# A change to a kernel

A Trainium2 kernel in raw Bass. Each change is traced through the code before it is run; then its result is given, and at the end why.

## The inputs

From the reference program:

~~~python
kernel_name = 'mk_gnn_resnorm_d2_gnn_r8_e57a64'
~~~

The reference program's inputs, by name, type and shape:

~~~text
x: float32 [12500, 64]
src: int32 [400000]
dst: int32 [400000]
L0_gnn_W1: float32 [128, 64]
L0_gnn_b1: float32 [64]
L0_gnn_W2: float32 [64, 64]
L0_gnn_b2: float32 [64]
L1_gnn_W: float32 [64, 256]
L1_gnn_att_src: float32 [1, 4, 64]
L1_gnn_att_dst: float32 [1, 4, 64]
L1_gnn_bias: float32 [64]
~~~

## The kernel

This version passes the check below. Parts that the changes do not touch are left out, as marked.

~~~python
import concourse.bass as bass
from concourse import mybir
from contextlib import ExitStack
N, E, D, H = 12500, 400000, 64, 4
P = 128
NB = -(-N // P)
LAST = N - (NB - 1) * P
TG = 8
GE = TG * P
GS = 8
TS = TG * GS
NT = E // P
NG = -(-E // GE)
NS = -(-NG // GS)
G = NS * GS
T = G * TG
EP = T * P
XW = D + 1 + H
UW = H * (D + 1)
YW = UW + H + 1
BIG = 2.0 ** 100
STEPS = G + NB - 1
AHEAD = 2 * GS - 1
PAST = AHEAD + 1
BF = 3 * D
PADNODE = 1000000
NC = -(-NT // P)
RL = NT - (NC - 1) * P
NU = -(-NC // 4)
NCH = 7
BC = NB // NCH
PAIRS = NB // 2
FOURS = -(-NB // 4)
XCUT = [0, 32, 64, NB]
QCUT = [0, 32, 64, 80, NB]
EPS = 1e-5
def build(nc, x, src, dst, W1, b1, W2, b2, W, att_src, att_dst, bias, out, q_dram, x_dram, srcT_dram,
          dstT_dram, dst_dram):
    f32, i32, bf16 = mybir.dt.float32, mybir.dt.int32, mybir.dt.bfloat16
    ALU, ACT, AX = mybir.AluOpType, mybir.ActivationFunctionType, mybir.AxisListType
    ds = bass.ds
    ctx = ExitStack()
    with ctx:
        def sb(name, shape, dt=f32):
            return ctx.enter_context(nc.sbuf_tensor(name, shape, dt))
        def sem(name):
            return ctx.enter_context(nc.semaphore(name))
# ... lines 48 to 50 left out
        S = sb("S", [P, 4 * TG, P], bf16)
        ST = sb("ST", [P, TG, P], bf16)
        Y = sb("Y", [P, TG, YW])
# ... lines 54 to 57 left out
        rowF = rowA[0:32, :]
        idx = sb("idx", [P, 2, TS], i32)
        dstc = sb("dstc", [P, 2, TS])
        edgeM = sb("edgeM", [P, 2 * TS, H])
        edgeE = sb("edgeE", [P, 2 * TS, H + 1])
        edgeA = sb("edgeA", [P, TG, 32])
        ident = sb("ident", [P, P])
# ... lines 65 to 73 left out
        zz = sb("zz", [P, 2, TG, H])
        lz = sb("lz", [P, 2, TG, H])
        dw = sb("dw", [P, TG, H])
        nz = sb("nz", [P, 3, H])
        mnew = sb("mnew", [P, H])
        warm = sb("warm", [P, 2])
        dd = sb("dd", [P, 2, H])
        ee = sb("ee", [P, 2, H])
        Tm = sb("Tm", [P, H, D + 1])
        usum = Tm[:, 0, 0:D]
        wsb = rowA[:, 0:H * D]
        attb = rowA[:, H * D:3 * H * D].rearrange("p (a c) -> p a c", a=2)
# ... lines 86 to 99 left out
        pu = ctx.enter_context(nc.psum_tensor("pu", [P, 2 * 512], f32))
        ps = [ctx.enter_context(nc.psum_tensor(f"ps{i}", [P, 512], f32)) for i in range(6)]
        ps += [pu[:, 0:512], pu[:, 512:1024]]
        iotas = [ps[3][:, 0:P], ps[5][:, 0:P]]
        wb = ps[1][:, 0:TG * H].rearrange("p (t h) -> p t h", h=H)
        x0 = state[:, 0:NB * D].rearrange("p (b d) -> p b d", d=D)
        pq = state[:, NB * D:4 * NB * D].bitcast(bf16).rearrange("p (x b k d) -> p x b k d", x=2, k=3, d=D)
        acc = state[:, :].rearrange("p (b h d) -> p b h d", h=H, d=D + 1)
        g0 = big[:, 0:TS * BF].bitcast(bf16).rearrange("p (t k d) -> p t k d", k=3, d=D)
        g0r = big[:, 0:TS * BF].bitcast(bf16).rearrange("p (t d) -> p t d", d=BF)
        g1 = big[:, 0:2 * TS * XW].rearrange("p (t d) -> p t d", d=XW)
        h1 = Yf[:, 0:TG * D].rearrange("p (t d) -> p t d", d=D)
        az1 = Yf[:, TG * D:2 * TG * D].rearrange("p (t d) -> p t d", d=D)
# ... lines 113 to 115 left out
        h1T = rowA[:, 0:4 * P].rearrange("p (t e) -> p t e", e=P)
        Sf = S[:, 2 * TG:4 * TG, :].rearrange("p t n -> p (t n)").bitcast(f32).rearrange("p (t n) -> p t n", n=P)
        rows_i = big[:, 0:NC * P].bitcast(i32)
        rows_f = big[:, NC * P:2 * NC * P]
        srcT = big[:, 2 * NC * P:2 * NC * P + T].bitcast(i32)
        dstT = big[:, 2 * NC * P + T:2 * NC * P + 2 * T]
        ln_t = [big[:, c * BC * D:(c + 1) * BC * D].rearrange("p (b d) -> p b d", d=D) for c in range(2)]
        spare = 2 * NC * P + 2 * T
        stT = [big[0:D + 1, spare + 4 * P * k:spare + 4 * P * (k + 1)] for k in range(2)]
        res = [big[:, spare + 4 * P * k:spare + 4 * P * (k + 1)] for k in range(2, 4)]
        xT = [rowA[:, 0:BC // 2 * P], rowX[:, 0:BC // 2 * P]]
        o2 = [Yf[:, k * 512:(k + 1) * 512] for k in range(4)]
        names = "idb b2 b2in load clr wf pad cst idn b_ld bt rows_in rf rt rc q_out t_out d_out".split()
        s = {n: sem("s_" + n) for n in names}
        idx_in = [sem("idx_in0"), sem("idx_in1")]
        dst_in = [sem("dst_in0"), sem("dst_in1")]
        gath = [[sem(f"gath{l}{p}") for p in range(2)] for l in range(2)]
        row_in = sem("row_in")
        fredge_flatd = sem("fredge_flatd")
        gdone = sem("gdone")
        LAGS = [{"rel": 0, "S": 0, "stp0": 0, "stp1": 0, "sts0": 0, "sts1": 0, "z0": 0, "z1": 0, "az0": 0,
                 "az1": 0, "h0": 1, "h1": 1, "htp": 1, "hts": 1, "z2": 1, "az2": 1,
                 "h2": 2, "hi": 2, "rest": 2, "mid": 2, "lo": 3, "U": 3, "us": 4, "acc": 4},
                {"rel": 0, "S": 0, "stp": 0, "sts": 0, "ad": 0, "adx": 1, "zz": 1,
                 "lz": 1, "dw": 1, "w": 1, "sf0": 1, "sf1": 2, "y0": 2, "y1": 2, "U0": 2, "U1": 2, "nz": 3,
                 "nl": 3, "np": 3, "mnew": 3, "dd": 3, "e": 3, "mb": 3, "tm": 3, "old": 3, "acc": 4}]
        L = [{n: sem(f"l{l}_{n}") for n in LAGS[l]} for l in range(2)]
        class Turn:
            def __init__(self, eng, l, sn, r=0, b=0, tail=-1):
                self.eng, self.l, self.sn, self.r, self.b, self.tail = eng, l, sn, r, b, tail
                self.values = {}
            def has(self, lag):
                return lag > self.tail
            def after(self, stage, back):
                if back not in self.values:
                    value = self.sn + (PAST + 1 - back)
                    self.values[back] = value if isinstance(value, int) else self.eng.snap(value)
                self.eng.wait_ge(L[self.l][stage], self.values[back])
        class Past:
            def __init__(self, eng, name, n, top):
                self.eng, self.top = eng, top
                self.regs = [eng.alloc_register(f"{name}{j}") for j in range(n)]
                for x in self.regs:
                    eng.reg_mov(x, 0)
            def back(self, n):
                return self.eng.snap(self.regs[n - 1], min_val=0, max_val=self.top)
            def push(self, value):
                for a, b in zip(self.regs[::-1], self.regs[-2::-1]):
                    self.eng.reg_mov(a, b)
                self.eng.reg_mov(self.regs[0], value)
        def tails(eng, l, turn):
            for k in range(4):
                turn(Turn(eng, l, STEPS + k, tail=k))
        def prime(eng, l, names):
            for n in names.split():
                eng.sem_inc(L[l][n], PAST - LAGS[l][n])
# ... lines 172 to 187 left out
        def supers(eng, body):
            with eng.Fori(0, NS // 2) as q:
                body(q * 2, q, 0)
                body(q * 2 + 1, q, 1)
            if NS % 2:
                body(NS - 1, NS // 2, 0)
        def apart(eng):
            eng.sem_inc(idle, 1)
        def steps(eng, l, i, first, turn):
            apart(eng)
            with eng.Fori(0, GS) as r:
                g = i * GS + r
                b0 = eng.snap(first, min_val=0, max_val=NB - 1)
                b1 = eng.value_load(Bt[0:1, ds(g + (AHEAD + 1), 1)], min_val=0, max_val=NB - 1)
                with eng.Fori(b0, b1 + 1) as b:
                    turn(Turn(eng, l, eng.snap(g + b), r, b))
                eng.reg_mov(first, b1)
        def first_block(eng, name):
            first = eng.alloc_register(name)
            eng.reg_mov(first, eng.value_load(Bt[0:1, AHEAD:AHEAD + 1], min_val=0, max_val=NB - 1))
            return first
        @block.sync
        def _(sp):
# ... lines 211 to 222 left out
            for h in range(2):
                sp.dma_start(wsb[h * D:(h + 1) * D, :], W[:, :]).then_inc(s["load"], 16)
            sp.dma_start(biasb[:, :], bias.rearrange("(a d) -> a d", a=1).to_broadcast([P, D])).then_inc(s["load"], 16)
            sp.dma_start(attb[:, 0, :], att_src.rearrange("a h d -> a (h d)").to_broadcast([P, H * D])
                         ).then_inc(s["load"], 16)
            sp.dma_start(attb[:, 1, :], att_dst.rearrange("a h d -> a (h d)").to_broadcast([P, H * D])
                         ).then_inc(s["load"], 16)
            sp.dma_start(dst_dram[0:E].rearrange("(a c) -> a c", a=16),
# ... lines 231 to 234 left out
            def q_chunk(k):
                sp.wait_ge(tab0["v"], -(-QCUT[k + 1] // 4))
                sp.dma_start(q_dram.rearrange("(b p) d -> p b d", p=P)[:, QCUT[k]:QCUT[k + 1], :],
                             pq[:, 1, QCUT[k]:QCUT[k + 1], :, :].rearrange("p b k d -> p b (k d)")
                             ).then_inc(s["q_out"], 16)
# ... lines 240 to 250 left out
            for l in range(2):
                def chunk(i, q, half):
                    sp.wait_ge(gdone, i + (l * NS + 1))
                    sp.dma_start(idx[:, half, :], srcT_dram[:, ds(i * TS, TS)]).then_inc(idx_in[half], 16)
                    sp.wait_ge(fredge_flatd, i + (l * NS + 1))
                    sp.dma_start(dstc[:, half, :], dstT_dram[:, ds(i * TS, TS)]).then_inc(dst_in[half], 16)
                    if l:
                        sp.wait_ge(sgv, i * 4 + 1)
                        for h in range(H):
                            sp.dma_start(rowD[h * GS:(h + 1) * GS, :],
                                         dst_dram[ds(i * (GS * GE), GS * GE)].rearrange("(g e) -> g e", g=GS)
                                         ).then_inc(row_in, 16)
# ... lines 263 to 265 left out
                if l == 0:
                    for c in range(NCH):
                        sp.wait_ge(x1_ok, c + 1)
                        sp.wait_ge(tab1["v"], c + 1)
                        sp.dma_start(x_dram.rearrange("(b p) d -> p b d", p=P)[:, c * BC:(c + 1) * BC, :],
                                     x1[:, c * BC:(c + 1) * BC, :]).then_inc(x_out, 16)
            sp.wait_ge(L[1]["y1"], STEPS + PAST)
            for h in range(H):
                sp.dma_start(wf[(h % 2) * D:(h % 2 + 1) * D, h // 2, :], W[:, h * D:(h + 1) * D]
# ... lines 275 to 283 left out
        def _(pool):
# ... lines 285 to 292 left out
            for l in range(2):
# ... lines 294 to 299 left out
                def gathers(i, q, half):
                    n = q + 1 + (0 if l == 0 else (NS - NS // 2 if half == 0 else NS // 2))
                    pool.wait_ge(idx_in[half], n * 16)
                    def steps_before(r):
                        gone = pool.value_load(Bt[0:1, ds(i * GS + r, 1)], min_val=0, max_val=NB - 1)
                        return pool.snap(i * GS + gone + (r + PAST - AHEAD))
                    free = steps_before(0)
                    for r in range(GS):
                        pool.wait_ge(L[l]["y1" if l else "z1"], free)
                        apart(pool)
                        for t in range(r * TG, r * TG + TG):
                            o = (g1 if l else g0r)[:, half * TS + t, :]
                            nc.gpsimd.indirect_dma_start(
                                o, None, x_dram if l else q_dram,
# ... lines 314 to 319 left out
        def _(dve):
            v = nc.vector
            count = [0]
            def link(ins):
                count[0] += 1
                ins.then_inc(vch, 1)
                dve.wait_ge(vch, count[0])
# ... lines 327 to 348 left out
            def rows(k):
                dve.wait_ge(s["rows_in"], 32 * (k + 1))
                if k:
                    dve.wait_ge(s["rt"], NU)
                link(v.tensor_copy(rows_f[:, 0:(NC - 1) * P], rows_i[:, 0:(NC - 1) * P]))
                v.tensor_copy(rows_f[0:RL, (NC - 1) * P:NC * P],
                              rows_i[0:RL, (NC - 1) * P:NC * P]).then_inc(s["rf"], 1)
            def weights():
                dve.wait_ge(s["load"], 8 * 16)
                for k in range(2):
                    link(v.tensor_tensor(attb[:, k, :], attb[:, k, :], wsb[:, :], ALU.mult))
                    for u in range(2):
                        link(v.tensor_reduce(va2[u * D:(u + 1) * D, (u * 2 + k) * H:(u * 2 + k + 1) * H],
                                             attb[u * D:(u + 1) * D, k, :].rearrange("p (h d) -> p h d", h=H),
                                             AX.X, ALU.add))
                link(v.tensor_copy(b2r[:, 1, :].rearrange("p (t d) -> p t d", d=D),
                                   b2r[:, 0:1, 0:D].to_broadcast([1, TG, D])))
                link(v.tensor_copy(b2p[:, 0, :], b2r[:, 1, :]))
                link(v.tensor_tensor(b2r[:, 1, :], b2r[:, 1, :], b2p[:, 0, :], ALU.subtract))
                link(v.tensor_copy(b2p[:, 1, :], b2r[:, 1, :]))
                v.tensor_tensor(b2p[:, 2, :], b2r[:, 1, :], b2p[:, 1, :], ALU.subtract).then_inc(s["b2"], 1)
            def four(ap, n):
                return ap[:, 0:n * P].rearrange("p (b x d) -> p x b d", x=2, d=D)
# ... lines 372 to 374 left out
                    dve.wait_ge(tab0["p0"], k + 1)
                    if k >= 2:
                        dve.wait_ge(tab0["v"], k - 1)
                    v.tensor_tensor(four(res[k % 2], n), four(ps[5 + k % 2 * 2], n), pq[:, :, k * 4:k * 4 + n, 0, :],
                                    ALU.subtract).then_inc(tab0["r"], 1)
                if k:
                    n = min(4, NB - (k - 1) * 4)
                    dve.wait_ge(tab0["p1"], k)
                    v.tensor_tensor(pq[:, :, k * 4 - 4:k * 4 - 4 + n, 2, :], four(res[(k - 1) % 2], n),
                                    pq[:, :, k * 4 - 4:k * 4 - 4 + n, 1, :], ALU.subtract).then_inc(tab0["v"], 1)
                if k == 6:
                    rows(0)
                if k == 12:
                    weights()
                if k == 15:
                    rows(1)
            def hv(ap, h):
                return ap[:, h * 4:(h + 1) * 4, :]
            def onehot(k, half, buf):
                k.after("S", 1)
                v.tensor_scalar(rel[:, :], dstc[:, half, ds(k.r * TG, TG)], blk[:, ds(k.b, 1)], None,
                                ALU.subtract).then_inc(L[k.l]["rel"], 1)
                k.after("rel", 0)
                v.tensor_tensor(S[:, ds(buf, TG), :], iotas[k.l][:, :].unsqueeze(1).to_broadcast([P, TG, P]),
                                rel[:, :].unsqueeze(2).to_broadcast([P, TG, P]),
                                ALU.is_equal).then_inc(L[k.l]["S"], 1)
            blocks = Past(dve, "block", 4, NB - 1)
            def turn0(half):
                m = L[0]
                def turn(k):
                    if k.has(4):
                        k.after("U", 4)
                        k.after("acc", 5)
                        v.tensor_reduce(usum[:, :], ps[6][:, 0:BF].rearrange("p (k d) -> p d k", k=3),
                                        AX.X, ALU.add).then_inc(m["us"], 1)
                    if k.has(3):
                        k.after("mid", 3)
                        v.tensor_tensor(h2p[:, 2, :], h2, h2p[:, 1, :], ALU.subtract).then_inc(m["lo"], 1)
                    if k.has(0):
                        onehot(k, half, (k.sn % 4) * TG)
                    elif k.has(3):
                        k.after("lo", 3)
                    if k.has(4):
                        b = blocks.back(4 - max(k.tail, 0))
                        k.after("us", 4)
                        v.tensor_tensor(x0[:, ds(b, 1), :], x0[:, ds(b, 1), :], usum[:, :].unsqueeze(1),
                                        ALU.add).then_inc(m["acc"], 1)
                    if k.has(1):
                        for h in range(2):
                            k.after(f"az{h}", 1)
                            v.tensor_tensor(hv(h1, h), ps[4 + h][:, 0:256].rearrange("p (t d) -> p t d", d=D),
                                            hv(az1, h), ALU.max).then_inc(m[f"h{h}"], 1)
                    if k.has(2):
                        k.after("az2", 2)
                        v.tensor_tensor(h2, ps[7][:, :], az2, ALU.max).then_inc(m["h2"], 1)
                        k.after("hi", 2)
                        v.tensor_tensor(h2, h2, h2p[:, 0, :], ALU.subtract).then_inc(m["rest"], 1)
                    if k.has(0):
                        blocks.push(k.b)
                return turn
            first0 = first_block(dve, "first0")
            def steps0(i, q, half):
                dve.wait_ge(dst_in[half], (q + 1) * 16)
                steps(dve, 0, i, first0, turn0(half))
                dve.sem_inc(fredge_flatd, 1)
            prime(dve, 0, "rel S h0 h1 h2 rest lo us acc")
            dve.sem_inc(fredge_flatd, 2)
            for n in (2, 4, 5, 6, 7):
# ... lines 443 to 448 left out
            tails(dve, 0, turn0(0))
            dve.wait_ge(L[0]["acc"], STEPS + PAST)
            link(v.memset(x1[:, :, D:D + 1], 1.0))
            def chunk_of(ap, c):
                return ap[:, c * BC:(c + 1) * BC]
            def centre(y, c, base):
                mm = mean[:, c * BC:(c + 1) * BC]
                link(v.tensor_reduce(mm, y, AX.X, ALU.add))
                link(v.tensor_scalar(mm, mm, 1.0 / D, None, ALU.mult))
                v.tensor_tensor(y, y, mm.unsqueeze(2).to_broadcast([P, BC, D]), ALU.subtract).then_inc(centred, 1)
            def spreads(c, base):
                vv = var[:, c * BC:(c + 1) * BC]
                dve.wait_ge(squared, base + c + 1)
                link(v.tensor_reduce(vv, ln_t[c % 2], AX.X, ALU.add))
                v.tensor_scalar(vv, vv, 1.0 / D, EPS, ALU.mult, ALU.add).then_inc(spread, 1)
            def scale(y, c, base):
                vv = var[:, c * BC:(c + 1) * BC]
                dve.wait_ge(rooted, base + c + 1)
                link(v.reciprocal(vv, vv))
                v.tensor_tensor(y, y, vv.unsqueeze(2).to_broadcast([P, BC, D]), ALU.mult).then_inc(normed, 1)
            def logits(c):
                dve.wait_ge(tab1["m"], c + 1)
                po = ps[6 + c % 2][:, 0:BC * 2 * H].rearrange("p (b e) -> p b e", e=2 * H)
                v.tensor_copy(adst[:, c * BC:(c + 1) * BC, :], po[:, :, H:2 * H])
                v.tensor_copy(x1[:, c * BC:(c + 1) * BC, D + 1:XW], po[:, :, 0:H]).then_inc(tab1["v"], 1)
# ... lines 474 to 487 left out
            link(v.tensor_tensor(adp[:, :, 2, :], Mx[:, :, :], adp[:, :, 1, :], ALU.subtract))
            link(v.tensor_tensor(Mx[:, :, :], x1[:, :, D + 1:XW], adst[:, :, :], ALU.add))
            link(v.scalar_tensor_tensor(Mx[:, :, :], Mx[:, :, :], 0.2, Mx[:, :, :], ALU.mult, ALU.max))
            for h in range(H):
                link(v.tensor_copy(acc[:, :, h, :], x1[:, :, 0:D + 1]))
            dve.wait_ge(x_out, 16 * NCH)
            link(v.tensor_tensor(x1[:, :, 0:D], x1[:, :, 0:D], biasb.unsqueeze(1).to_broadcast([P, NB, D]), ALU.add))
            link(v.memset(S[:, :, :], 0.0))
            link(v.tensor_copy(iotas[1][:, :], iotas[0][:, :]))
            link(v.memset(rowR[:, 0:1], -BIG))
            link(v.memset(rowR[:, GE:GE + 1], -BIG))
            link(v.memset(ps[2][:, :], 0.0))
            link(v.memset(ps[6][:, :], 0.0))
            link(v.memset(ps[7][:, :], 0.0))
            link(v.memset(Y[:, :, :], 0.0))
            link(v.memset(mnew[:, :], 0.0))
            link(v.memset(warm[:, :], 0.0))
            link(v.memset(wb[:, :, :], 0.0))
            link(v.memset(Tm[:, :, :], 0.0))
            prime(dve, 1, "rel S adx zz lz dw y0 y1 nz nl np mnew dd old acc")
            dve.sem_inc(clean, 1)
            def maxima(i, q, half):
                def lk(n, ins):
                    ins.then_inc(dvs, 1)
                    dve.wait_ge(dvs, i * 8 + n)
                dve.wait_ge(gath[1][half], q * (16 * TS) + 16 * TS)
                dve.sem_inc(gdone, 1)
                gt = g1[:, half * TS:(half + 1) * TS, D + 1:XW].rearrange("p (g j) h -> p j h g", j=TG)
                for h in range(H):
                    a = v.tensor_copy(edgeA[:, :, h * GS:(h + 1) * GS], gt[:, :, h, :])
                a.then_inc(sgv, 1)
                dve.wait_ge(row_in, i * (16 * H) + 16 * H)
                lk(1, v.tensor_tensor(rowR[:, 1:GE], rowD[:, 1:GE], rowD[:, 0:GE - 1], ALU.not_equal))
                lk(2, v.tensor_scalar(rowR[:, 1:GE], rowR[:, 1:GE], -BIG, None, ALU.mult))
                dve.wait_ge(sgp, i * 2 + 1)
                for h in range(2):
                    lk(3 + h, v.tensor_tensor_scan(rowF[:, h * 512:h * 512 + 512],
                                                   rowR[:, h * 512:h * 512 + 512], ps[3 + h][0:32, :],
                                                   -BIG if h == 0 else rowF[:, 511:512], ALU.add, ALU.max))
                rowM = rowD[:, :].bitcast(f32)
                v.tensor_tensor_scan(rowM[:, ::-1], rowR[:, 1:GE + 1][:, ::-1], rowF[:, ::-1],
                                     -BIG, ALU.add, ALU.max).then_inc(sgv, 1)
                dve.wait_ge(sgv, i * 4 + 3)
                v.tensor_scalar(rowF[0:GS, :], rowR[0:GS, 1:GE + 1], -1.0, None, ALU.is_lt).then_inc(sgv, 1)
                dve.wait_ge(sgp, i * 2 + 2)
                own = ds(half * TS, TS)
                pm = ps[3][:, 0:TG * 32].rearrange("p (j h g) -> p j h g", j=TG, h=H)
                for h in range(H):
                    a = v.tensor_copy(edgeM[:, own, h].rearrange("p (g j) -> p j g", j=TG), pm[:, :, h, :])
                lk(5, a)
                fl = ps[3][:, 256:256 + TG * GS].rearrange("p (j g) -> p j g", j=TG)
                lk(6, v.tensor_copy(edgeE[:, own, H].rearrange("p (g j) -> p j g", j=TG), fl))
                lk(7, v.tensor_tensor(edgeE[:, own, 0:H], edgeM[:, own, :],
                                      edgeE[:, own, H:H + 1].to_broadcast([P, TS, H]), ALU.mult))
                lk(8, v.tensor_scalar(edgeE[:, own, H].rearrange("p (g j) -> p j g", j=TG), fl, BIG, None,
                                      ALU.mult))
                dve.sem_inc(sgv, 1)
            tiles = Past(dve, "tile", 2, 2 * TS - TG)
            blocks1 = Past(dve, "blk", 4, NB - 1)
            def weigh(k, h, at):
                k.after(f"U{h}", 3)
                rows = slice(h * 4, h * 4 + 4)
                v.tensor_tensor(Y[:, rows, 0:UW].rearrange("p t (h d) -> p t h d", h=H),
                                g1[:, ds(at + h * 4, 4), 0:D + 1].unsqueeze(2).to_broadcast([P, 4, H, D + 1]),
                                wb[:, rows, :].unsqueeze(3).to_broadcast([P, 4, H, D + 1]),
                                ALU.mult).then_inc(L[1][f"y{h}"], 1)
            def turn1(half):
                m = L[1]
                def turn(k):
                    t = max(k.tail, 0)
                    if k.has(2):
                        at = tiles.back(2 - t)
                        k.after("w", 2)
                        weigh(k, 0, at)
                    if k.has(4):
                        ab = acc[:, ds(blocks1.back(4 - t), 1), :, :].rearrange("p b h d -> p (b h) d")
                        k.after("old", 4)
                        k.after("tm", 4)
                        v.tensor_tensor(ab, ab, Tm[:, :, :], ALU.add).then_inc(m["acc"], 1)
                    if k.has(1):
                        here = tiles.back(1)
                        zf = zz[:, :, :, :].rearrange("p a t h -> p (a t h)")
                        k.after("ad", 1)
                        v.tensor_reduce(adx[:, :, :],
                                        ps[2][:, 0:TG * 3 * H].rearrange("p (t k h) -> p t h k", k=3, h=H),
                                        AX.X, ALU.add).then_inc(m["adx"], 1)
                    if k.has(3):
                        b = blocks1.back(3 - t)
                        mb = Mx[:, ds(b, 1), :]
                        ends = pu[:, ds(((k.sn + 1) % 2) * 512, YW)]
                        k.after("U1", 3)
                        v.tensor_tensor(nz[:, 0:1, :], ends[:, UW:UW + H].unsqueeze(1), adst[:, ds(b, 1), :],
                                        ALU.add).then_inc(m["nz"], 1)
                    if k.has(1):
                        k.after("adx", 1)
                        v.tensor_tensor(zz[:, 0], g1[:, ds(here, TG), D + 1:XW], adx[:, :, :], ALU.add)
                        v.tensor_tensor(zz[:, 1], edgeM[:, ds(here, TG), :], adx[:, :, :], ALU.add
                                        ).then_inc(m["zz"], 1)
                    if k.has(3):
                        k.after("nz", 3)
                        v.scalar_tensor_tensor(nz[:, 1, :], nz[:, 0, :], 0.2, nz[:, 0, :], ALU.mult, ALU.max
                                               ).then_inc(m["nl"], 1)
                    if k.has(1):
                        k.after("zz", 1)
                        v.scalar_tensor_tensor(lz[:, :, :, :].rearrange("p a t h -> p (a t h)"), zf, 0.2, zf,
                                               ALU.mult, ALU.max).then_inc(m["lz"], 1)
                    if k.has(3):
                        k.after("nl", 3)
                        v.scalar_tensor_tensor(nz[:, 2, :], ends[:, UW + H:YW].to_broadcast([P, H]), -BIG,
                                               nz[:, 1, :], ALU.add, ALU.add).then_inc(m["np"], 1)
                    if k.has(1):
                        k.after("lz", 1)
                        v.tensor_tensor(dw[:, :, :], lz[:, 0], lz[:, 1], ALU.subtract).then_inc(m["dw"], 1)
                    if k.has(3):
                        k.after("np", 3)
                        v.tensor_tensor(mnew[:, :].unsqueeze(1), nz[:, 2:3, :], mb, ALU.max
                                        ).then_inc(m["mnew"], 1)
                        k.after("mnew", 3)
                        v.tensor_tensor(dd[:, 0:1, :], mb, mnew[:, :].unsqueeze(1), ALU.subtract)
                        v.tensor_tensor(dd[:, 1, :], nz[:, 2, :], mnew[:, :], ALU.subtract).then_inc(m["dd"], 1)
                    if k.has(0):
                        k.after("sf1", 2)
                        onehot(k, half, (k.sn % 2) * TG)
                    if k.has(2):
                        weigh(k, 1, at)
                    if k.has(3):
                        ab = acc[:, ds(b, 1), :, :].rearrange("p b h d -> p (b h) d")
                        k.after("e", 3)
                        v.tensor_tensor(ab, ab, ee[:, 0, :].unsqueeze(2).to_broadcast([P, H, D + 1]), ALU.mult
                                        ).then_inc(m["old"], 1)
                    if k.has(0):
                        tiles.push(k.r * TG + half * TS)
                        blocks1.push(k.b)
                return turn
            first1 = first_block(dve, "first1")
            def steps1(i, q, half):
                maxima(i, q, half)
                dve.wait_ge(dst_in[half], (q + 1 + (NS - NS // 2 if half == 0 else NS // 2)) * 16)
                steps(dve, 1, i, first1, turn1(half))
                dve.sem_inc(fredge_flatd, 1)
            supers(dve, steps1)
            tails(dve, 1, turn1(0))
            dve.wait_ge(L[1]["acc"], STEPS + PAST)
            link(v.tensor_scalar(Mx[:, :, :], acc[:, :, :, D], 1e-16, None, ALU.add))
            link(v.reciprocal(Mx[:, :, :], Mx[:, :, :]))
            link(v.tensor_scalar(Mx[:, :, :], Mx[:, :, :], 1.0 / H, None, ALU.mult))
            def heads(j):
                if j >= 4:
                    dve.wait_ge(fin["tp"], j - 3)
                v.tensor_tensor(o2[j % 4].rearrange("p (b h d) -> p b h d", b=2, h=H), acc[:, j * 2:j * 2 + 2, :, 0:D],
                                Mx[:, j * 2:j * 2 + 2, :].unsqueeze(3).to_broadcast([P, 2, H, D]), ALU.mult
                                ).then_inc(fin["st"], 1)
            def residual(g):
                n = min(8, NB - g * 8)
                dve.wait_ge(fin["m"], g * 4 + n // 2)
                v.tensor_tensor(x1[:, g * 8:g * 8 + n, 0:D], x1[:, g * 8:g * 8 + n, 0:D],
                                ps[6 + g % 2][:, 0:n * D].rearrange("p (b d) -> p b d", d=D), ALU.add
                                ).then_inc(fin["v"], 1)
            ready_at = {(c * BC + BC - 1) // 8 * 4 + 5: c for c in range(NCH)}
            for j in range(-2, max(ready_at) + 3):
                if j + 2 < PAIRS:
                    heads(j + 2)
# ... lines 650 to 661 left out
        def _(pe):
            t_ = nc.tensor
            pe.wait_ge(s["idn"], 2)
            def index_rows(k, q):
                pe.wait_ge(s["rf"], k + 1)
                u = k * NU + q
                if u >= 2:
                    pe.wait_ge(s["rc"], u - 1)
                for c in range(q * 4, min(q * 4 + 4, NC)):
                    n = P if c < NC - 1 else RL
                    last = t_.transpose(ps[u % 2][:, c % 4 * P:c % 4 * P + n], rows_f[0:n, c * P:c * P + P],
                                        ident[0:n, 0:n])
                last.then_inc(s["rt"], 1)
# ... lines 675 to 698 left out
            pe.wait_ge(s["bt"], 2)
            def transposes(k, buf):
                k.after("S", 0)
                hot = S[:, ds(buf, TG), :]
                for h in range(2):
                    k.after(f"sts{h}", 1)
                    o = ps[h][:, 0:2 * P].bitcast(bf16)
                    for t in range(4):
                        last = t_.transpose(o[:, t * P:t * P + P], hot[:, h * 4 + t, :], identb[:, :])
                    last.then_inc(L[k.l][f"stp{h}"], 1)
            def turn0(half):
                m = L[0]
                def turn(k):
                    if k.has(3):
                        buf = ((k.sn + 1) % 4) * TG
                        hot = S[:, ds(buf, TG), :]
                        k.after("lo", 3)
                        k.after("us", 4)
                        for t in range(TG):
                            last = t_.matmul(ps[6][:, 0:BF].rearrange("p (k d) -> p k d", k=3), hot[:, t, :],
                                             h2p[:, :, t * D:t * D + D], start=(t == 0), stop=(t == TG - 1))
                        last.then_inc(m["U"], 1)
                    if k.has(0):
                        transposes(k, (k.sn % 4) * TG)
                    if k.has(1):
                        k.after("hts", 2)
                        for h in range(2):
                            k.after(f"h{h}", 1)
                            for j in range(2):
                                last = t_.transpose(ps[2][:, (h * 2 + j) * P:(h * 2 + j) * P + P],
                                                    h1[:, h * 4 + 2 * j:h * 4 + 2 * j + 2, :]
                                                    .rearrange("p t d -> p (t d)"), ident[:, :])
                        last.then_inc(m["htp"], 1)
                    if k.has(0):
                        for h in range(2):
                            k.after(f"sts{h}", 0)
                            for j in range(3):
                                t_.matmul(ps[4 + h][:, 0:256], identb[:, :],
                                          g0[:, ds(k.r * TG + (half * TS + 4 * h), 4), j, :], start=(j == 0),
                                          stop=False, skip_group_check=True)
                            for t in range(4):
                                for j in range(3):
                                    last = t_.matmul(ps[4 + h][:, t * D:t * D + D], ST[:, h * 4 + t, :],
                                                     pq[:, 0, ds(k.b, 1), j, :], start=False,
                                                     stop=(t == 3 and j == 2), skip_group_check=True)
                            last.then_inc(m[f"z{h}"], 1)
                    if k.has(1):
                        k.after("h2", 2)
                        t_.matmul(ps[7][:, :], onesb[:, :], b2q[:, :], start=True, stop=False,
                                  skip_group_check=True)
                        k.after("hts", 1)
                        for j in range(4):
                            last = t_.matmul(ps[7][:, j * P:j * P + P], h1T[:, j, :], w2d[:, :], start=False,
                                             stop=(j == 3), skip_group_check=True)
                        last.then_inc(m["z2"], 1)
                return turn
            first0 = first_block(pe, "pe_first0")
            def steps0(i, q, half):
                pe.wait_ge(gath[0][half], q * (16 * TS) + 16 * TS)
                pe.sem_inc(gdone, 1)
                steps(pe, 0, i, first0, turn0(half))
# ... lines 760 to 799 left out
            def sums(k, h):
                k.after(f"sf{h}", 2)
                k.after(f"y{h}", 2)
                bank = pu[:, ds((k.sn % 2) * 512, YW)]
                for t in range(h * 4, h * 4 + 4):
                    last = t_.matmul(bank, Sf[:, t, :], Y[:, t, :], start=(t == 0),
                                     stop=(t == 7))
                last.then_inc(L[1][f"U{h}"], 1)
            def turn(k):
                if k.has(2):
                    k.after("tm", 4)
                    sums(k, 0)
                if k.has(0):
                    k.after("S", 0)
                    k.after("sts", 1)
                    o = ps[0][:, :].bitcast(bf16)
                    hot = S[:, ds((k.sn % 2) * TG, TG), :]
                    for t in range(TG):
                        last = t_.transpose(o[:, t * P:t * P + P], hot[:, t, :], identb[:, :])
                    last.then_inc(L[1]["stp"], 1)
                if k.has(2):
                    sums(k, 1)
                if k.has(0):
                    dests = adp[:, ds(k.b, 1), :, :].rearrange("p b k h -> p (b k h)")
                    k.after("adx", 1)
                    k.after("sts", 0)
                    for t in range(TG):
                        last = t_.matmul(ps[2][:, t * 3 * H:(t + 1) * 3 * H], ST[:, t, :], dests,
                                         start=True, stop=True)
                    last.then_inc(L[1]["ad"], 1)
            first1 = first_block(pe, "pe_first1")
            def steps1(i, q, half):
                turns(i)
                steps(pe, 1, i, first1, turn)
# ... lines 834 to 857 left out
        def _(act):
# ... lines 859 to 862 left out
            def rows(k):
                a = (src, dst)[k]
                if k:
                    act.wait_ge(s["rf"], 1)
                act.dma_start(rows_i[:, 0:(NC - 1) * P].rearrange("p (c e) -> p c e", e=P),
                              a[0:(NC - 1) * P * P].rearrange("(c p e) -> p c e", p=P, e=P)
                              ).then_inc(s["rows_in"], 16)
                act.dma_start(rows_i[0:RL, (NC - 1) * P:NC * P],
                              a[(NC - 1) * P * P:E].rearrange("(p e) -> p e", e=P)).then_inc(s["rows_in"], 16)
            def index_rows(k, q):
                act.wait_ge(s["rt"], k * NU + q + 1)
                n = min(4 * P, NT - q * 4 * P)
                a_.copy((srcT, dstT)[k][:, q * 4 * P:q * 4 * P + n], ps[(k * NU + q) % 2][:, 0:n]
                        ).then_inc(s["rc"], 1)
            def four(ap, n):
                return ap[:, 0:n * P].rearrange("p (b x d) -> p x b d", x=2, d=D)
            for k in range(FOURS + 2):
                if k < FOURS:
                    n = min(4, NB - k * 4)
                    act.wait_ge(tab0["tp"], k + 1)
                    if k >= 2:
                        act.wait_ge(tab0["m"], k - 1)
                    a_.copy(stT[k % 2][0:D, 0:n * P], ps[4 + k % 2 * 2][0:D, 0:n * P]).then_inc(tab0["tc"], 1)
                if 1 <= k <= FOURS:
                    a = k - 1
                    n = min(4, NB - a * 4)
                    act.wait_ge(tab0["m"], a + 1)
                    a_.copy(pq[:, :, a * 4:a * 4 + n, 0, :], four(ps[5 + a % 2 * 2], n)).then_inc(tab0["p0"], 1)
                if k >= 2:
                    a = k - 2
                    n = min(4, NB - a * 4)
                    act.wait_ge(tab0["r"], a + 1)
                    a_.copy(pq[:, :, a * 4:a * 4 + n, 1, :], four(res[a % 2], n)).then_inc(tab0["p1"], 1)
                if k == 2:
                    rows(0)
# ... lines 898 to 904 left out
            def to_sbuf(k):
                for h in range(2):
                    k.after(f"stp{h}", 0)
                    a_.copy(ST[:, h * 4:h * 4 + 4, :],
                            ps[h][:, 0:2 * P].bitcast(bf16).rearrange("p (t n) -> p t n", t=4)
                            ).then_inc(L[k.l][f"sts{h}"], 1)
            def turn0(k):
                m = L[0]
                if k.has(0):
                    to_sbuf(k)
                if k.has(2):
                    k.after("U", 3)
                    k.after("h2", 2)
                    a_.copy(h2p[:, 0, :], h2).then_inc(m["hi"], 1)
                if k.has(1):
                    k.after("htp", 1)
                    a_.copy(h1T[:, :, :], ps[2][:, :].rearrange("p (t n) -> p t n", t=4)).then_inc(m["hts"], 1)
                if k.has(2):
                    k.after("rest", 2)
                    a_.copy(h2p[:, 1, :], h2).then_inc(m["mid"], 1)
                if k.has(0):
                    for h in range(2):
                        k.after(f"z{h}", 0)
                        a_.mul(az1[:, h * 4:h * 4 + 4, :],
                               ps[4 + h][:, 0:256].rearrange("p (t d) -> p t d", d=D), 0.01
                               ).then_inc(m[f"az{h}"], 1)
                if k.has(1):
                    k.after("z2", 1)
                    a_.mul(az2, ps[7][:, :], 0.01).then_inc(m["az2"], 1)
            first0 = first_block(act, "act_first0")
            def steps0(i, q, half):
                steps(act, 0, i, first0, turn0)
# ... lines 937 to 940 left out
            def square(y, c, base):
                act.wait_ge(centred, base + c + 1)
                if c >= 2:
                    act.wait_ge(spread, base + c - 1)
                a_.activation(ln_t[c % 2], y, ACT.Square).then_inc(squared, 1)
            def root(c, base):
                vv = var[:, c * BC:(c + 1) * BC]
                act.wait_ge(spread, base + c + 1)
                a_.activation(vv, vv, ACT.Sqrt).then_inc(rooted, 1)
            square(x0[:, 0:BC, :], 0, 0)
            for c in range(NCH):
                if c + 1 < NCH:
                    square(x0[:, (c + 1) * BC:(c + 2) * BC, :], c + 1, 0)
                root(c, 0)
                act.wait_ge(normed, c + 1)
                a_.copy(x1[:, c * BC:(c + 1) * BC, 0:D], x0[:, c * BC:(c + 1) * BC, :]).then_inc(x1_ok, 1)
                for h, us in enumerate((range(0, 4), range(4, BC // 2))):
                    act.wait_ge(tab1["tp"], c * 2 + 1 + h)
                    if c >= 2:
                        act.wait_ge(tab1["m"], c - 1)
                    a_.copy(xT[c % 2][:, us[0] * P:(us[-1] + 1) * P], ps[4 + h][:, 0:len(us) * P]
                            ).then_inc(tab1["tc"], 1)
            act_tiles = Past(act, "act_tile", 2, 2 * TS - TG)
            act_blocks = Past(act, "act_block", 3, NB - 1)
            def ends(k, h, back):
                k.after(f"U{h}", back + 1)
                at = act_tiles.back(back - max(k.tail, 0))
                a_.copy(Y[:, h * 4:h * 4 + 4, UW:YW], edgeE[:, ds(at + h * 4, 4), :])
                a_.copy(Sf[:, h * 4:h * 4 + 4, :], S[:, ds(((k.sn + back) % 2) * TG + 4 * h, 4), :]
                        ).then_inc(L[1][f"sf{h}"], 1)
            def turn1(half):
                m = L[1]
                def turn(k):
                    if k.has(2):
                        ends(k, 1, 2)
                    if k.has(3):
                        k.after("dd", 3)
                        a_.activation(ee[:, :, :], dd[:, :, :], ACT.Exp).then_inc(m["e"], 1)
                        b = act_blocks.back(3 - max(k.tail, 0))
                        a_.copy(Mx[:, ds(b, 1), :], mnew[:, :].unsqueeze(1)).then_inc(m["mb"], 1)
                    if k.has(3):
                        k.after("e", 3)
                        for h in range(H):
                            a = a_.activation(Tm[:, h, :], pu[:, ds(((k.sn + 1) % 2) * 512 + h * (D + 1), D + 1)],
                                              ACT.Copy, scale=ee[:, 1, h:h + 1])
                        a.then_inc(m["tm"], 1)
                    if k.has(1):
                        ends(k, 0, 1)
                    if k.has(0):
                        k.after("stp", 0)
                        a_.copy(ST[:, :, :], ps[0][:, :].bitcast(bf16).rearrange("p (t n) -> p t n", t=TG)
                                ).then_inc(m["sts"], 1)
                    if k.has(1):
                        k.after("y1", 2)
                        a_.activation(wb[:, :, :], dw[:, :, :], ACT.Exp).then_inc(m["w"], 1)
                    if k.has(0):
                        act_tiles.push(k.r * TG + half * TS)
                        act_blocks.push(k.b)
                return turn
            first1 = first_block(act, "act_first1")
            def steps1(i, q, half):
                a_.activation(warm[:, 1:2], warm[:, 0:1], ACT.Exp)
                steps(act, 1, i, first1, turn1(half))
            prime(act, 1, "sts w sf0 sf1 e mb tm")
            act.wait_ge(clean, 2)
            act.wait_ge(sgv, 5)
            supers(act, steps1)
            tails(act, 1, turn1(0))
            ready_at = {(c * BC + BC - 1) // 8 * 4 + 5: c for c in range(NCH)}
            for j in range(max(ready_at) + 2):
                if j < PAIRS:
                    act.wait_ge(fin["tp"], j + 1)
                    if j >= 2:
                        act.wait_ge(fin["m"], j - 1)
                    a_.copy(Sf[:, j % 2 * 4:j % 2 * 4 + 4, :], ps[4 + j % 2][:, :].rearrange("p (t n) -> p t n", t=4)
                            ).then_inc(fin["tc"], 1)
                if j in ready_at:
# ... lines 1018 to 1021 left out
_IN = ["x", "src", "dst", "L0_gnn_W1", "L0_gnn_b1", "L0_gnn_W2", "L0_gnn_b2", "L1_gnn_W", "L1_gnn_att_src",
       "L1_gnn_att_dst", "L1_gnn_bias"]
def kernel(**inputs):
# ... lines 1025 to 1031 left out
    for name in _IN:
        a = _np.ascontiguousarray(inputs[name])
        arrays["in_" + name] = a
        args.append(nc.dram_tensor("in_" + name, a.shape, _mybir.dt.from_np(a.dtype), kind="ExternalInput").ap())
    args.append(nc.dram_tensor("out_0", (N, D), f32, kind="ExternalOutput").ap())
    for name, shape, dt in (("q_dram", (NB * P, BF), _mybir.dt.bfloat16), ("x_dram", (NB * P, XW), f32),
                            ("srcT_dram", (P, T), i32), ("dstT_dram", (P, T), f32), ("dst_dram", (EP,), i32)):
        args.append(nc.dram_tensor(name, shape, dt, kind="Internal").ap())
# ... lines 1040 to 1043 left out
~~~

## The check

Each version is built for the chip and then run in the instruction-level simulator with its race detector on. The run must end, and the outputs must be finite and agree with the reference within bounds. A version can fail by a data race, a semaphore race, a deadlock, NaN or inf, wrong values, a read of memory that it has not written, or a refusal by the build. The simulator fills memory that was never written with NaN and refuses most reads of bytes that still belong to an earlier tile.

## Change 1, to the kernel above

~~~diff
--- before.py
+++ after.py
@@ -137,8 +137,8 @@
                  "az1": 0, "h0": 1, "h1": 1, "htp": 1, "hts": 1, "z2": 1, "az2": 1,
                  "h2": 2, "hi": 2, "rest": 2, "mid": 2, "lo": 3, "U": 3, "us": 4, "acc": 4},
                 {"rel": 0, "S": 0, "stp": 0, "sts": 0, "ad": 0, "adx": 1, "zz": 1,
-                 "lz": 1, "dw": 1, "w": 1, "sf0": 1, "sf1": 2, "y0": 2, "y1": 2, "U0": 2, "U1": 2, "nz": 3,
-                 "nl": 3, "np": 3, "mnew": 3, "dd": 3, "e": 3, "mb": 3, "tm": 3, "old": 3, "acc": 4}]
+                 "lz": 1, "dw": 1, "w": 1, "sf0": 1, "sf1": 1, "y0": 2, "y1": 2, "U0": 2, "U1": 2, "nz": 3,
+                 "nl": 3, "np": 3, "mnew": 3, "dd": 3, "e": 3, "mb": 3, "tm": 3, "old": 4, "acc": 4}]
         L = [{n: sem(f"l{l}_{n}") for n in LAGS[l]} for l in range(2)]
         class Turn:
             def __init__(self, eng, l, sn, r=0, b=0, tail=-1):
@@ -390,10 +390,11 @@
                     rows(1)
             def hv(ap, h):
                 return ap[:, h * 4:(h + 1) * 4, :]
-            def onehot(k, half, buf):
+            def places(k, half):
                 k.after("S", 1)
                 v.tensor_scalar(rel[:, :], dstc[:, half, ds(k.r * TG, TG)], blk[:, ds(k.b, 1)], None,
                                 ALU.subtract).then_inc(L[k.l]["rel"], 1)
+            def onehot(k, buf):
                 k.after("rel", 0)
                 v.tensor_tensor(S[:, ds(buf, TG), :], iotas[k.l][:, :].unsqueeze(1).to_broadcast([P, TG, P]),
                                 rel[:, :].unsqueeze(2).to_broadcast([P, TG, P]),
@@ -411,7 +412,8 @@
                         k.after("mid", 3)
                         v.tensor_tensor(h2p[:, 2, :], h2, h2p[:, 1, :], ALU.subtract).then_inc(m["lo"], 1)
                     if k.has(0):
-                        onehot(k, half, (k.sn % 4) * TG)
+                        places(k, half)
+                        onehot(k, (k.sn % 4) * TG)
                     elif k.has(3):
                         k.after("lo", 3)
                     if k.has(4):
@@ -504,6 +506,7 @@
             link(v.memset(warm[:, :], 0.0))
             link(v.memset(wb[:, :, :], 0.0))
             link(v.memset(Tm[:, :, :], 0.0))
+            link(v.memset(ee[:, :, :], 1.0))
             prime(dve, 1, "rel S adx zz lz dw y0 y1 nz nl np mnew dd old acc")
             dve.sem_inc(clean, 1)
             def maxima(i, q, half):
@@ -555,15 +558,22 @@
                 m = L[1]
                 def turn(k):
                     t = max(k.tail, 0)
+                    if k.has(0):
+                        places(k, half)
                     if k.has(2):
                         at = tiles.back(2 - t)
                         k.after("w", 2)
                         weigh(k, 0, at)
+                    if k.has(0):
+                        k.after("sf1", 2)
+                        onehot(k, (k.sn % 2) * TG)
+                    if k.has(2):
+                        weigh(k, 1, at)
                     if k.has(4):
                         ab = acc[:, ds(blocks1.back(4 - t), 1), :, :].rearrange("p b h d -> p (b h) d")
-                        k.after("old", 4)
-                        k.after("tm", 4)
-                        v.tensor_tensor(ab, ab, Tm[:, :, :], ALU.add).then_inc(m["acc"], 1)
+                        k.after("e", 4)
+                        v.tensor_tensor(ab, ab, ee[:, 0, :].unsqueeze(2).to_broadcast([P, H, D + 1]), ALU.mult
+                                        ).then_inc(m["old"], 1)
                     if k.has(1):
                         here = tiles.back(1)
                         zf = zz[:, :, :, :].rearrange("p a t h -> p (a t h)")
@@ -571,6 +581,10 @@
                         v.tensor_reduce(adx[:, :, :],
                                         ps[2][:, 0:TG * 3 * H].rearrange("p (t k h) -> p t h k", k=3, h=H),
                                         AX.X, ALU.add).then_inc(m["adx"], 1)
+                    if k.has(4):
+                        k.after("old", 4)
+                        k.after("tm", 4)
+                        v.tensor_tensor(ab, ab, Tm[:, :, :], ALU.add).then_inc(m["acc"], 1)
                     if k.has(3):
                         b = blocks1.back(3 - t)
                         mb = Mx[:, ds(b, 1), :]
@@ -605,16 +619,6 @@
                         k.after("mnew", 3)
                         v.tensor_tensor(dd[:, 0:1, :], mb, mnew[:, :].unsqueeze(1), ALU.subtract)
                         v.tensor_tensor(dd[:, 1, :], nz[:, 2, :], mnew[:, :], ALU.subtract).then_inc(m["dd"], 1)
-                    if k.has(0):
-                        k.after("sf1", 2)
-                        onehot(k, half, (k.sn % 2) * TG)
-                    if k.has(2):
-                        weigh(k, 1, at)
-                    if k.has(3):
-                        ab = acc[:, ds(b, 1), :, :].rearrange("p b h d -> p (b h) d")
-                        k.after("e", 3)
-                        v.tensor_tensor(ab, ab, ee[:, 0, :].unsqueeze(2).to_broadcast([P, H, D + 1]), ALU.mult
-                                        ).then_inc(m["old"], 1)
                     if k.has(0):
                         tiles.push(k.r * TG + half * TS)
                         blocks1.push(k.b)
@@ -960,39 +964,38 @@
                         act.wait_ge(tab1["m"], c - 1)
                     a_.copy(xT[c % 2][:, us[0] * P:(us[-1] + 1) * P], ps[4 + h][:, 0:len(us) * P]
                             ).then_inc(tab1["tc"], 1)
-            act_tiles = Past(act, "act_tile", 2, 2 * TS - TG)
+            act_tiles = Past(act, "act_tile", 1, 2 * TS - TG)
             act_blocks = Past(act, "act_block", 3, NB - 1)
-            def ends(k, h, back):
-                k.after(f"U{h}", back + 1)
-                at = act_tiles.back(back - max(k.tail, 0))
+            def ends(k, h):
+                k.after(f"U{h}", 2)
+                at = act_tiles.back(1 - max(k.tail, 0))
                 a_.copy(Y[:, h * 4:h * 4 + 4, UW:YW], edgeE[:, ds(at + h * 4, 4), :])
-                a_.copy(Sf[:, h * 4:h * 4 + 4, :], S[:, ds(((k.sn + back) % 2) * TG + 4 * h, 4), :]
+                a_.copy(Sf[:, h * 4:h * 4 + 4, :], S[:, ds(((k.sn + 1) % 2) * TG + 4 * h, 4), :]
                         ).then_inc(L[1][f"sf{h}"], 1)
             def turn1(half):
                 m = L[1]
                 def turn(k):
-                    if k.has(2):
-                        ends(k, 1, 2)
+                    if k.has(1):
+                        ends(k, 0)
+                    if k.has(0):
+                        k.after("stp", 0)
+                        a_.copy(ST[:, :, :], ps[0][:, :].bitcast(bf16).rearrange("p (t n) -> p t n", t=TG)
+                                ).then_inc(m["sts"], 1)
+                    if k.has(1):
+                        k.after("dw", 1)
+                        k.after("y1", 2)
+                        a_.activation(wb[:, :, :], dw[:, :, :], ACT.Exp).then_inc(m["w"], 1)
+                        ends(k, 1)
                     if k.has(3):
                         k.after("dd", 3)
                         a_.activation(ee[:, :, :], dd[:, :, :], ACT.Exp).then_inc(m["e"], 1)
                         b = act_blocks.back(3 - max(k.tail, 0))
                         a_.copy(Mx[:, ds(b, 1), :], mnew[:, :].unsqueeze(1)).then_inc(m["mb"], 1)
-                    if k.has(3):
                         k.after("e", 3)
                         for h in range(H):
                             a = a_.activation(Tm[:, h, :], pu[:, ds(((k.sn + 1) % 2) * 512 + h * (D + 1), D + 1)],
                                               ACT.Copy, scale=ee[:, 1, h:h + 1])
                         a.then_inc(m["tm"], 1)
-                    if k.has(1):
-                        ends(k, 0, 1)
-                    if k.has(0):
-                        k.after("stp", 0)
-                        a_.copy(ST[:, :, :], ps[0][:, :].bitcast(bf16).rearrange("p (t n) -> p t n", t=TG)
-                                ).then_inc(m["sts"], 1)
-                    if k.has(1):
-                        k.after("y1", 2)
-                        a_.activation(wb[:, :, :], dw[:, :, :], ACT.Exp).then_inc(m["w"], 1)
                     if k.has(0):
                         act_tiles.push(k.r * TG + half * TS)
                         act_blocks.push(k.b)
~~~

### Trace

1. The diff, hunk by hunk.
   - `LAGS[1]`: `sf1` 2→1, `old` 3→4.
   - `onehot` is split into `places` (writes `rel`) and `onehot` (writes `S`). Layer 0 calls them back to back.
   - `memset(ee, 1.0)` is added before `clean`.
   - DVE `turn1`: `places` goes first, then `weigh` 0, `onehot`, `weigh` 1, `old` (now element sn-4), `adx`, `acc`. The old positions are removed.
   - ACT: `act_tiles` has one register; `ends(k, h)` always takes element sn-1; the turn order becomes ends0, `sts`, `w` (with a new `dw` wait), ends1, `e`, `mb`, `tm`.
   - Memory touched includes `S`, `Sf`, `Y`, `ee`, `Tm`, `acc`, `wb` in `ps[1]`, `pu`.

2. Meaning of the waits. `after(stage, back)` waits for sn + 17 - back, since PAST = 16. A stage of lag g is primed to 16 - g and increments once per turn. So the wait means that element sn-back has passed the stage, which happens in turn sn-back+g. Totals: `sf1` gets 15 + (STEPS + 1) = STEPS + 16, and `old` gets 12 + (STEPS + 4) = STEPS + 16. Both lags match the guards `k.has(1)` and `k.has(4)`.

3. Turn 0, `sf1`. DVE `k.after("sf1", 2)` wants 15 and the prime is 15, so it passes. PE `sums(k, 1)` also wants 15, so it may run before any `ends(k, 1)`. Does it then read unwritten `Sf[:, 4:8]`? `Sf` is the bitcast of `S[:, 2*TG:4*TG]`, and `memset(S[:, :, :], 0.0)` covers it; `memset(Y[:, :, :], 0.0)` covers `Y`. The operands are zeros. PE's wait on `clean` lies in omitted lines, but `sf0` already has lag 1, so `sums(k, 0)` reads `Sf[:, 0:4]` on that same footing.

4. Turn 0, `old`. `after("e", 4)` wants 13 and `e` is primed to 13. `ee` now holds 1.0 by the linked memset, so block 0 is multiplied by 1. `after("old", 4)` wants 13: the prime of 12 plus this turn's increment. `tm` wants 13, primed 13, and `Tm` is zero. Next, `nz` for element -3 reads zeroed `pu`; `nz[2]` is about -BIG, `mnew` = `mb`, `dd[0]` = 0 and `dd[1]` = -BIG. `ee` becomes 1 and 0, harmless at turn 1. The last prologue elements behave alike.

5. Middle turn sn = 20. `old` handles element 16 and reads `ee`. ACT wrote that `ee` in turn 19. Can ACT turn 20 overwrite it for element 17 too soon? ACT waits `dd` of element 17. In DVE turn 20, `dd` follows `old` and the wait `k.after("old", 4)` before `acc`, so the read is complete. That closes the write after read.

6. The `acc` row: `acc` of element 15 (turn 19) writes a block that `old` of element 16 may read in turn 20. No direct wait on `acc` stands there. `after("e", 4)` needs `e(16)`, which waited for `dd(16)` in DVE turn 19, issued after `acc(15)`. The Trainium skill gives VectorE a strict FIFO queue but warns that a read after write without a semaphore sees stale data. Here the route goes through a semaphore of a later Vector instruction, with several waited instructions between. `Tm` is protected likewise: ACT writes it after `dd`, long after `acc` read the earlier one. The add waits for both `old(16)` and `tm(16)`. Multiply then add for each element, elements in order, is the same arithmetic.

7. `Mx` and `mnew`. The `mnew` instruction for element 17 must see the update from element 16. DVE waits `tm(16)` before `acc`, and ACT issues `mb(16)` before `tm(16)`, with the completed `e` wait between issue points. The wait still precedes `nz`. ACT's read of `mnew` is likewise over before DVE rewrites it. `dd` and `ee[:, 1]` are finished with by the same `tm` wait.

8. `wb` and `dw`. Formerly `y1(sn-2)` came after `dw(sn-1)` in the DVE turn and so covered it. Now `weigh(k, 1)` comes before it, so `y1` no longer proves `dw`. The new `k.after("dw", 1)` supplies that. `k.after("y1", 2)` still guards both the overwrite of `wb` and the bank of `ps[1]`. DVE rewrites `dw` only after `k.after("w", 2)` of the same turn. All are closed.

9. `S` double buffer. At turn 20 `onehot` writes buffer 0, last holding element 18. Readers: PE `stp(18)`, ACT `sf0(18)` and `sf1(18)`. `sf1(18)` is issued in ACT turn 19, after `sf0(18)` and after `sts(18)` in turn 18, which waited `stp(18)`. The wait on `sf1`, back 2, covers them. `ends(k, 1)` reads buffer (20+1)%2 = 1, holding element 19, already proved written by the wait on `stp(19)`. It overwrites `Sf[:, 4:8]` only after `U1(18)`, the PE read, and `Y[:, 4:8, UW:YW]` under the same wait. DVE writes the disjoint columns 0:UW after `U1(17)`.

10. `rel` and `dstc`. `places` waits `S(19)` before rewriting `rel`; `onehot` waits `rel(20)`. In the last turn of a super step that wait also proves the `dstc` read finished before `sem_inc(fredge_flatd, 1)`.

11. `edgeE`. ACT's first operation in a turn is now `ends(k, 0)`. Is the data of a new super step there? At turn e+1 it waits `U0(e-1)`, which needs `y0(e-1)` from DVE turn e+1, after `maxima`. For reuse of the half, DVE turn e+2 waits `sf1(e)`, and each super step has at least 8 turns, so reads end before the half is rewritten. At turn 0 ACT has `wait_ge(sgv, 5)`, and half 0 is filled.

12. Deadlock. DVE turn sn waits on others only for turn sn-1: `w`, `U0`, `U1`, `sf1`, `e`, `tm`, `ad`. PE turn sn waits DVE turn sn, ACT turn sn-1, and `sts(sn)` only before `ad`. ACT turn sn waits `U0(sn-2)`, `stp(sn)`, then `dw`/`y1`, then `U1(sn-2)`, then `dd`. `U1` stands before the `sts(sn)` wait on PE, and `sts(sn)` precedes ends1 on ACT. No cycle forms.

13. PSUM `pu`. At turn 20 PE writes bank 0 after `tm(16)`, which follows the DVE reads of `nz` and `np` for 16. DVE and ACT read bank 1 for element 17, ACT only after `dd(17)`. PE returns to bank 1 in turn 21 after `tm(17)`. The earlier `U1` touches only its own bank. `ps[2]` keeps the pair `ad`/`adx`.

14. Tails and pool. `act_tiles` with one register: `regs[-2::-1]` of a one-element list is empty, so `push` only writes register 0. At tail 0, `back(1)` is element STEPS-1 and `has(1)` is false later. DVE tail 3 takes `blocks1.back(1)` = STEPS-1, whose `e` came in ACT tail 2. `y1` keeps its lag and `zz(e)` comes one turn before `y1(e)`, so the wait before the gathers still covers the `g1` reads. Sync's `y1` wait before loading `wf` fires a little earlier in tail 1; by then no lag-1 or lag-2 reader remains on DVE, though the place of `wf` is in omitted lines.

15. Operands: the only new instruction is a VectorE memset of SBUF `ee`, legal. `ab`, `at` and `b` are set under guards at least as wide as their uses. The riskiest new access is `old` reading `ee` one turn later; `k.after("old", 4)` before `dd` closes it. The forecast is that the version passes, with a small remainder for the omitted `wf` and `turns` lines.

Verdict before the run: it passes the check (chance of passing: 93 in 100).

### Result

The version passed the check. It also gave the right result on a Trainium2 chip.

## Why change 1 passed

A near version read memory that it had not written, or went out of bounds:

~~~text
RuntimeError: Attempt to read data for sbuf tensor ee (id: 35) accessed memory that's uninitialized
~~~

From that version to this one:

~~~diff
--- before.py
+++ after.py
@@ -507,4 +507,5 @@
             link(v.memset(wb[:, :, :], 0.0))
             link(v.memset(Tm[:, :, :], 0.0))
+            link(v.memset(ee[:, :, :], 1.0))
             prime(dve, 1, "rel S adx zz lz dw y0 y1 nz nl np mnew dd old acc")
             dve.sem_inc(clean, 1)
~~~

The change was easiest to break at turn 0 of layer 1, in the read of `ee` by the multiply of `acc`. It used to wait `k.after("e", 3)`, which wants 0 + 17 - 3 = 14. The prime gives `e` 16 - 3 = 13, so the count came only with ACT's own Exp into `ee` in turn 0. Moved to lag 4, the multiply waits `k.after("e", 4)`, which wants 13. The prime alone meets it, so VectorE may read `ee` before any Exp has written it.

The line `link(v.memset(ee[:, :, :], 1.0))` writes those bytes first, and `link` waits for it on the same engine. The value matters as well: 1.0 leaves `acc` unchanged, and `Tm` added next is zero.

The near version lacks only that line, and its message names `ee` as uninitialized. The message does not name the instruction; the turn-0 multiply is the likely reader. In turn 1 the real Exp supplies 1, because zeroed `pu` gives `mnew` = `mb`.

The rule comes from the code, a primed semaphore proving no write, and from the message. In steady state `k.after("old", 4)` stands before `dd`, so ACT cannot overwrite `ee` under the read. The new `k.after("dw", 1)` replaces the order that the later `weigh(k, 1)` used to give.

The trace in hindsight. Step 4 decided it: the wait of 13 met by the prime of 13, and `ee` at 1.0 from the linked memset. Step 15 ranks the steady-state read of `ee` as riskiest, while the near version's run points to the first turn, which step 4 had already closed. Step 7 orders `mb` by ACT's issue order and by `tm` after it; no printed wait names `mb`, and the passing kernel has the same order. Steps 3, 11 and 14 rest partly on left-out lines: PE's wait on `clean`, the starting count of `sgv`, and the place of `wf`. The pass leaves no failure from these in the checked run, and the chip run gave the right result.

To carry over. When a software-pipelined stage with primed semaphores moves a turn later than its producer, compare its turn-0 wait with the prime. If the prime alone meets it, check that every operand has been written, with a value that leaves the result unchanged.
